# A change to a kernel

A Trainium2 kernel in raw Bass. Each change is traced through the code before it is run; then its result is given, and at the end why.

## The inputs

From the reference program:

~~~python
kernel_name = 'mk_metaformer_d4_conv_nhwc768_r4_ae4983'
~~~

The reference program's inputs, by name, type and shape:

~~~text
x: float32 [4, 16, 16, 192]
L0_conv_qkv_w: float32 [144, 48]
L0_conv_proj_w: float32 [192, 192]
L0_conv_proj_b: float32 [192]
L0_ffn_Wg: float32 [3, 192]
L0_ffn_W1: float32 [3, 192, 768]
L0_ffn_b1: float32 [3, 768]
L0_ffn_W2: float32 [3, 768, 192]
L0_ffn_b2: float32 [3, 192]
L1_conv_w1: complex64 [4, 48, 48]
L1_conv_b1: complex64 [4, 48]
L1_conv_w2: complex64 [4, 48, 48]
L1_conv_b2: complex64 [4, 48]
L1_conv_Wb: float32 [192, 192]
L1_conv_bb: float32 [192]
L1_ffn_w_router: float32 [192, 8]
L1_ffn_wi: float32 [8, 192, 768]
L1_ffn_wo: float32 [8, 768, 192]
L2_conv_w_qkv: float32 [576, 192]
L2_conv_b_qkv: float32 [576]
L2_conv_lora_A: float32 [12, 192]
L2_conv_lora_B: float32 [576, 12]
L2_conv_w_proj: float32 [192, 192]
L2_conv_b_proj: float32 [192]
L2_conv_rel_pos_h: float32 [31, 16]
L2_conv_rel_pos_w: float32 [31, 16]
L2_ffn_Wg: float32 [192, 8]
L2_ffn_W1: float32 [8, 192, 768]
L2_ffn_b1: float32 [8, 768]
L2_ffn_W2: float32 [8, 768, 192]
L2_ffn_b2: float32 [8, 192]
L3_conv_qkv_w: float32 [192, 576]
L3_conv_qkv_b: float32 [576]
L3_conv_FacTu_w: float32 [192, 16]
L3_conv_q_facts_w: float32 [16, 16]
L3_conv_v_facts_w: float32 [16, 16]
L3_conv_FacTv_w: float32 [16, 192]
L3_conv_rel_pos_h: float32 [95, 16]
L3_conv_rel_pos_w: float32 [95, 16]
L3_conv_proj_w: float32 [192, 192]
L3_conv_proj_b: float32 [192]
L3_ffn_Wg: float32 [3, 192]
L3_ffn_W1: float32 [3, 192, 768]
L3_ffn_b1: float32 [3, 768]
L3_ffn_W2: float32 [3, 768, 192]
L3_ffn_b2: float32 [3, 192]
~~~

## The kernel

This version passes the check below. Parts that the changes do not touch are left out, as marked.

~~~python
import itertools
from contextlib import ExitStack
import numpy as np
import concourse.bass as bass
from concourse import mybir
F32 = mybir.dt.float32
F32R = mybir.dt.float32r
I32 = mybir.dt.int32
U32 = mybir.dt.uint32
ALU = mybir.AluOpType
ACT = mybir.ActivationFunctionType
AX_X = mybir.AxisListType.X
P = 128
# ... lines 14 to 16 left out
IMGS = 4
SIDE = 16
IMG_TOK = SIDE * SIDE
TOK = IMGS * IMG_TOK
TILES = TOK // P
HEADS = 12
HD = 16
GROUPS = 3
GH = HEADS // GROUPS
# ... lines 26 to 28 left out
HALF_HEADS = HEADS // 2
# ... lines 30 to 51 left out
class Chain:
    def __init__(self, eng, sem):
        self.eng, self.sem, self.count, self.base = eng, sem, 0, None
    def step(self, ins):
        self.count += 1
        ins.then_inc(self.sem, 1)
        self.eng.wait_ge(self.sem, self.count if self.base is None else self.base + self.count)
    def enter(self, i, per):
        self.before, self.per, self.count, self.base = self.count, per, 0, i * per + self.count
# ... lines 61 to 63 left out
class Net:
    def __init__(self, nc, ctx, dram):
# ... lines 66 to 72 left out
        self.ident = sb("ident", [P, P])
# ... lines 74 to 89 left out
        self.psum = ctx.enter_context(nc.psum_tensor("psum", [P, 8, 512], F32))
        self.rel = self.area[0:HC, 0:2 * SIDE * HC].rearrange("p (n a b) -> p n a b", n=2, a=SIDE)
        self.q_parts = sb("q_parts", [P, HEADS, IMG_TOK], F32R)
# ... lines 93 to 102 left out
        self.q_dram = nc.dram_tensor("q_scratch", [2, 2, 3, HC, IMGS, IMG_TOK], F32, kind="Internal").ap()
        self.k_dram = nc.dram_tensor("k_scratch", [2, 2, HC, IMGS, IMG_TOK], F32, kind="Internal").ap()
# ... lines 105 to 109 left out
        self.o_dram = nc.dram_tensor("o_scratch", [IMGS, HEADS, IMG_TOK, HD], F32, kind="Internal").ap()
    def sb(self, name, shape, dt=F32):
        return self.ctx.enter_context(self.nc.sbuf_tensor(name, shape, dt))
    def sem(self, name):
        self.sems.append(self.nc.alloc_semaphore(name))
        return self.sems[-1]
# ... lines 116 to 130 left out
class Preparation:
    def __init__(self, net, l0, l2, l3, near, fourier):
        self.net, self.l2, self.l3 = net, l2, l3
# ... lines 134 to 158 left out
        self.first = [(net.x_res[:, half * n:half * (n + 1), :], x[:, half * n:half * (n + 1), :]) for n in range(2)]
# ... lines 160 to 168 left out
        ps = self.net.psum
# ... lines 170 to 182 left out
    def low_rank_sums(self, dve):
        ps, done = self.net.psum, self.lowrank_ps
        dve.wait_ge(self.loaded, DMA * len(self.third))
        for k in range(2):
            for piece in range(2):
                dve.wait_ge(done, 2 * k + piece + 1)
                w = self.l2.w[:, k, 288 * piece:288 * (piece + 1)]
                dve.tensor_tensor(w, ps[0:HC, 1 + 2 * k + piece, 0:288], w, ALU.add).then_inc(self.added, 1)
        dve.wait_ge(done, 6)
        for n in range(2):
            dve.tensor_copy(self.fac_mid[:, n, :], ps[0:16, 5, D * n:D * (n + 1)]).then_inc(self.l3_mid, 1)
        for k in range(2):
            for n in range(2):
                dve.wait_ge(done, 8 + 2 * k)
                w = self.l3.w[:, k, 2 * D * n:2 * D * n + D]
                dve.tensor_tensor(w, ps[0:HC, 6 + k, D * n:D * (n + 1)], w, ALU.add).then_inc(self.added, 1)
def load_input(net, near, prep):
    nc = net.nc
    first = DMA * len(prep.first)
    with nc.Block() as block:
        @block.sync
        def _(sp):
            start_loads(net, sp, prep.first[0::2], prep.first_loaded)
            sp.wait_ge(prep.first_loaded, first)
        @block.scalar
        def _(act):
            start_loads(net, act, prep.first[1::2], prep.first_loaded)
        @block.vector
        def _(dve):
            dve.memset(net.eps[:, 0:1], 1e-6)
            dve.memset(net.eps[:, 1:2], 1e-5)
            dve.memset(net.ones[:, :], 1.0)
            dve.memset(net.v_stage[:, :, :, :], 0.0).then_inc(prep.own, 1)
            dve.wait_ge(prep.own, 1)
            dve.memset(net.v_stage[:, :, :, HD:HD + 1], 1.0)
            dve.tensor_copy(net.ones_r[:, :], net.ones[:, :])
        @block.gpsimd
        def _(pool):
            nc.gpsimd.memset(near.padded, 0.0)
def keep_busy(net, pe, products, bank=3):
    for _ in range(products):
        pe.matmul(net.psum[:, bank, 0:P], net.ident[:, :], net.ident[:, :], start=True, stop=True)
# ... lines 225 to 235 left out
class Norm:
    BANKS = (0, 1), (4, 5), (6, 0), (1, 4)
    def __init__(self, net, n, gate=None, split=False):
        tag = f"ln{n}"
        self.net, self.which, self.gate, self.split = net, n % 2, gate, split
# ... lines 241 to 253 left out
        net = self.net
# ... lines 255 to 259 left out
    def normalise(self, dve, q):
        net = self.net
        dve.wait_ge(self.std_ready, q + 1)
        dve.reciprocal(net.rstd[:, 2 * q:2 * q + 2], net.std[:, 2 * q:2 * q + 2]).then_inc(self.rstd_ready, 1)
# ... lines 264 to 278 left out
        net = self.net
# ... lines 280 to 292 left out
    def turn(self, pe, q, banks):
        net = self.net
        for half in range(2):
            for k in range(2):
                ins = pe.transpose(net.psum[0:HC, banks[half], P * k:P * (k + 1)],
                                   net.x_norm[:, 2 * q + k, HC * half:HC * (half + 1)], net.ident[:, :])
            ins.then_inc(self.turned, 1)
    def route(self, pe, q):
        net, gate = self.net, self.gate
# ... lines 302 to 313 left out
        net = self.net
# ... lines 315 to 317 left out
    def take_turned(self, act, q, banks):
        net = self.net
        for half in range(2):
            act.wait_ge(self.turned, 2 * q + half + 1)
            act.copy(net.x_chan[:, half, IMG_TOK * q:IMG_TOK * (q + 1)],
# ... lines 323 to 332 left out
    def split_high(self, act, q):
        net, tiles = self.net, slice(2 * q, 2 * q + 2)
        act.wait_ge(self.normed, q + 1)
        act.copy(net.experts.high[:, tiles, :], net.x_norm[:, tiles, 0:D]).then_inc(self.tokens_high, 1)
    def split_low(self, dve, q):
        net, tiles = self.net, slice(2 * q, 2 * q + 2)
        dve.wait_ge(self.tokens_high, q + 1)
        dve.wait_ge(self.normed, q + 1)
# ... lines 341 to 351 stand in the diff
                start_loads(net, sp, loads, sem)
            if first is not None:
                loads, sem = first
                sp.wait_ge(sem, DMA * len(loads))
        @block.vector
        def _(dve):
            norm.vector(dve)
        @block.scalar
        def _(act):
            norm.scalar(act)
        @block.tensor
        def _(pe):
            norm.tensor(pe)
def start_loads(net, queue, loads, loaded):
    with net.nc.allow_non_contiguous_dma(reason="a few bias rows"):
        for dst, src in loads:
            queue.dma_start(dst, src).then_inc(loaded, DMA)
def need(eng, sem, value):
    if not (isinstance(value, int) and value <= 0):
        eng.wait_ge(sem, value)
class Parts:
    def __init__(self, net):
# ... lines 374 to 381 left out
        after = 2 * SIDE * HC + 8 * TOK
# ... lines 383 to 386 left out
        two, rel_w_high = at(2), at(0)
# ... lines 388 to 392 left out
        self.values = [[of[:, n, :] for n in range(2)] for of in (self.query, *self.rel_values, self.keys)]
KEY = 3
def attention(net, m):
    nc, ps, tag = net.nc, net.psum, m.tag
    sem = net.sem
# ... lines 398 to 409 left out
    exp_done, mix_sb = sem(tag + "_exp_done"), sem(tag + "_mix_chan")
    mixed_sb = sem(tag + "_mixed_sbuf")
# ... lines 412 to 415 left out
    PAIRS = HEADS // 2
    q_parts, k_parts = net.q_parts, net.k_parts
    K0 = 64
    REL = 4
    units = [(kind, half, 0, IMGS) for kind in range(kinds) for half in range(2)]
    of_keys = len(units)
    units += [(KEY, half, 2 * tc, 2 * tc + 2) for tc in range(2) for half in range(2)]
# ... lines 423 to 426 left out
    def store(eng, kind, half, part, first, last, done):
        dst = net.k_dram[part, half] if kind == KEY else net.q_dram[part, half, kind]
        src = (parts.high, parts.low)[part][kind][half]
        src = src.bitcast(F32) if part == 0 else src
        eng.dma_start(dst[:, first:last, :], src.rearrange("p (i t) -> p i t", i=IMGS)[:, first:last, :]).then_inc(done, DMA)
    def load_queries(eng, i, piece):
        half, (first, last) = piece // 2, PIECES[piece]
        for at, part, of in ((0, 0, kinds), (K0, 1, kinds), (QROWS, 0, 1)):
            src = net.q_dram[part, half, 0:of, :, i, :].rearrange("k (c n) t -> (k c) n t", n=HALF_HEADS)
            eng.dma_start(q_parts[at:at + HD * of, first:last, :].bitcast(F32),
                          src[:, first - HALF_HEADS * half:last - HALF_HEADS * half, :]).then_inc(loaded[piece], DMA)
    def load_keys(eng, i, piece):
        half, (first, last) = piece // 2, PIECES[piece]
        for at, part in ((0, 0), (K0, 0), (QROWS, 1)):
            src = net.k_dram[part, half, :, i, :].rearrange("(c n) t -> c n t", n=HALF_HEADS)
            eng.dma_start(k_parts[at:at + HD, first:last, :].bitcast(F32),
                          src[:, first - HALF_HEADS * half:last - HALF_HEADS * half, :]).then_inc(loaded[piece], DMA)
    def take_high(act, first, last):
        for kind, half, i, end in units[first:last]:
            at = slice(IMG_TOK * i, IMG_TOK * end)
            act.copy(parts.high[kind][half][:, at], parts.values[kind][half][:, at]).then_inc(high_sb, 1)
    def take_low(dve, first, last):
        for n in range(first, last):
            kind, half, i, end = units[n]
            at = slice(IMG_TOK * i, IMG_TOK * end)
            dve.wait_ge(high_sb, n + 1)
            dve.tensor_tensor(parts.low[kind][half][:, at], parts.values[kind][half][:, at], parts.high[kind][half][:, at],
# ... lines 454 to 485 left out
    def project_scalar(act):
# ... lines 487 to 493 left out
        for b in range(4):
            act.wait_ge(rel_ps, b + 1)
            act.copy(rel_h[:, :, REL * b:REL * (b + 1), :],
# ... lines 497 to 510 left out
    def project_vector(dve):
        def keys(b):
            half, tc = b % 2, b // 2
            dve.wait_ge(qk_ps, 4 + b + 1)
            dve.tensor_scalar(parts.keys[:, half, 512 * tc:512 * (tc + 1)], ps[0:HC, 4 + b, :],
                              m.bq[:, 1, half:half + 1], 0.25, ALU.add, ALU.mult).then_inc(k_sb, 1)
        def values(first):
            for b in (first, first + 1):
                dve.wait_ge(v_ps, b + 1)
                dve.tensor_tensor(net.v_tok[:, 2 * b:2 * b + 2, :],
                                  ps[:, 2 + b, 0:2 * D].rearrange("p (t c) -> p t c", t=2),
                                  m.bv[:, :, :].to_broadcast([P, 2, D]), ALU.add).then_inc(v_sb, 1)
# ... lines 523 to 568 left out
    with nc.Block() as block:
        @block.sync
        def _(sp):
# ... lines 572 to 577 left out
            def load_image(i, between=()):
                for piece, (first, last) in enumerate(PIECES):
                    sp.wait_ge(scored, i * HEADS + (last - HEADS))
# ... lines 581 to 597 left out
            sp.wait_ge(high_sb, len(units))
            sp.wait_ge(low_sb, len(units))
# ... lines 600 to 607 left out
        def _(pe):
# ... lines 609 to 622 left out
            def score(n, s):
                need(pe, exp_done, 2 * (n - 1))
                for b in range(2):
                    pe.wait_ge((shift_by_vector, shift_ready)[b], n + 1)
                    h = 2 * s + b
                    for k in range(2):
                        out = ps[:, 2 + 2 * (s % 2) + b, IMG_TOK * k:IMG_TOK * (k + 1)].rearrange("p (c t) -> p c t", c=2)
                        keys = slice(P * k, P * (k + 1))
# ... lines 631 to 633 left out
            def turn(quad):
                pe.wait_ge(mix_sb, quad + 1)
                need(pe, mixed_sb, quad)
                for c in range(2):
                    ins = pe.transpose(ps[:, 7, P * c:P * (c + 1)], net.mix_chan[:, P * c:P * (c + 1)], net.ident[:, :])
# ... lines 639 to 655 left out
            def mix_quad(j, g):
                if g < 2:
                    pe.wait_ge(v_set, 2 * j + (g + 1))
                need(pe, mix_sb, j * GROUPS + g)
                for h in range(GH * g, GH * (g + 1)):
                    pe.wait_ge(exp_done, j * HEADS + (h + 1))
# ... lines 662 to 668 left out
            last = IMGS * PAIRS
            mix_quad(IMGS - 1, GROUPS - 2)
            score(last - 1, PAIRS - 1)
# ... lines 672 to 675 left out
        def _(act):
            def exponential(n, s, free):
                need(act, mixed_ps, free)
                for b in range(2):
                    act.wait_ge(scored, 2 * n + (b + 1))
                    act.activation(net.probs_t[s % 3][:, b, :, :].rearrange("p k t -> p (k t)"),
                                   ps[:, 2 + 2 * (s % 2) + b, :], ACT.Exp).then_inc(exp_done, 1)
            def take_mix(quad):
                act.wait_ge(mixed_ps, quad + 1)
                need(act, turned, quad)
                act.copy(net.mix_chan[:, :], ps[:, 6, 0:IMG_TOK]).then_inc(mix_sb, 1)
            def step(i, s):
                early = isinstance(i, int)
                if s % 2 == 0 and (not early or s >= 4):
                    j, g = quad_at(i, s)
                    take_mix(j * GROUPS + g)
                if not early or s >= 1:
                    exponential(i * PAIRS + (s - 1), (s - 1) % PAIRS, i * GROUPS + (s - 2) // 2)
            project_scalar(act)
            for _ in all_steps(act, step):
                pass
            take_mix(IMGS * GROUPS - 2)
            exponential(IMGS * PAIRS - 1, PAIRS - 1, IMGS * GROUPS - 1)
            take_mix(IMGS * GROUPS - 1)
        @block.vector
        def _(dve):
            chain = Chain(dve, own)
            def maximum(i, s):
# ... lines 704 to 706 left out
                ins = dve.tensor_reduce(most, ps[:, 0:2, :].rearrange("p b (c k) -> p (b c) k", c=2), AX_X, ALU.max, negate=True)
                ins.then_inc(max_ready, 1)
                dve.wait_ge(max_ready, n + 1)
                need(dve, scored, 2 * (n - 1))
                dve.tensor_tensor(*shift_of(n, s, 0)).then_inc(shift_by_vector, 1)
            def finish(i, g):
                dve.wait_ge(turned, i * GROUPS + (g + 1))
                heads = ps[:, 7, 0:IMG_TOK].rearrange("p (c n x) -> p c n x", c=2, n=GH)
                inv = net.inv_sum[:, group(g), :]
                chain.step(dve.reciprocal(inv, heads[:, :, :, HD].rearrange("p c n -> p n c")))
                for c in range(2):
                    scale = inv[:, :, c:c + 1].to_broadcast([P, GH, HD])
                    dst = net.mixed[:, tile_of(i, c), HD * GH * g:HD * GH * (g + 1)].rearrange("p t (n x) -> p (t n) x", x=HD)
                    ins = dve.tensor_tensor(dst, heads[:, c, :, 0:HD], scale, ALU.mult)
                ins.then_inc(mixed_sb, 1)
# ... lines 722 to 736 left out
        def _(pool):
            def stage_v(i, side):
                need(pool, mixed_ps, i * GROUPS + (side + 2 - GROUPS))
                heads = slice(HEADS // 2 * side, HEADS // 2 * (side + 1))
# ... lines 741 to 743 left out
            def shift(i, s):
                n = i * PAIRS + s
                pool.wait_ge(max_ready, n + 1)
                need(pool, scored, 2 * (n - 1))
# ... lines 748 to 760 left out
            nc.gpsimd.tensor_tensor(net.x_res[:, :, :], net.x_res[:, :, :],
                                    m.pb[:, :, :].to_broadcast([P, TILES, D]), ALU.add)
# ... lines 763 to 769 left out
            pool.wait_ge(high_sb, len(units))
            pool.wait_ge(low_sb, len(units))
            for _ in all_steps(pool, step, 2):
                pass
class Near:
    RING = 4
    def __init__(self, net):
        area = net.area
        sides = [SIDE + 2 * (g + 1) for g in range(GROUPS)]
        at = 0
        self.keys, self.values = [], []
        for kind in (self.keys, self.values):
            for side in sides:
                kind.append(area[:, at:at + 2 * side * side].rearrange("p (n a b) -> p n a b", n=2, a=side))
                at += 2 * side * side
        self.padded = area[:, 0:at]
        def take(size):
            nonlocal at
            at += size
            return area[:, at - size:at]
# ... lines 790 to 795 stand in the diff
        self.by_vector = net.w1[:, :, :, :].rearrange("p b k f -> p (b k f)").rearrange(each, r=self.RING, s=3)
        self.by_pool = net.w2[:, :, :, :].rearrange("p b k f -> p (b k f)").rearrange(each, r=3, s=3)
QUARTER = IMG_TOK // 4
NEAR_JOBS = [(0, 0), (0, 1), (0, 2), (1, 0), (1, 1), (1, 2)]
def window(padded, g, n, dy, first, rows):
    dil = g + 1
    of = padded[g][:, n, dil * dy + first:dil * dy + first + rows, 0:SIDE]
    part, row, col = of.ap
    return bass.AP(tensor=of.tensor, offset=of.offset, ap=[list(part), [dil, 3], list(row), list(col)])
def near_attention(net, m, near, prep):
    nc, ps, tag = net.nc, net.psum, m.tag
    sem = net.sem
# ... lines 808 to 816 stand in the diff
    RING = near.RING
    JOB_BANKS = 4, 5, 6, 7
# ... lines 819 to 826 stand in the diff
    def unit(n, g, dy):
        return (n * GROUPS + g) * 3 + dy
    def vector_unit(n, g, dy):
        return (n * GROUPS + g) * 2 + dy
    def query_times_keys(eng, out, query, n, g, dy):
        query = query.rearrange("p (s a b) -> p s a b", s=1, a=SIDE).to_broadcast([P, 3, SIDE, SIDE])
        return eng.tensor_tensor(out.rearrange("p s (a b) -> p s a b", a=SIDE), query,
                                 window(near.keys, g, n, dy, 0, SIDE), ALU.mult)
    with nc.Block() as block:
        @block.sync
        def _(sp):
            start_loads(net, sp, prep.third, prep.loaded)
            for n in range(2):
                for g in range(GROUPS):
                    for k in range(2):
                        sp.wait_ge(mixed_sb, 2 * (n * GROUPS + g) + k + 1)
                        i = 2 * n + k
                        src = net.mixed[:, 2 * i:2 * i + 2, :].rearrange("p t c -> p (t c)")[
                            :, 2 * HD * GH * g:2 * HD * GH * (g + 1)].rearrange("p (h x) -> p h x", h=GH)
                        dst = net.o_dram[i, GH * g:GH * (g + 1), :, :].rearrange("h (p t) c -> p h (t c)", t=2)
                        sp.dma_start(dst, src).then_inc(m.stored[n], DMA)
                    if n == 1 and g == 0:
                        sp.wait_ge(m.stored[0], DMA * 2 * GROUPS)
                        for i in range(2):
                            reread_image(net, m, sp, i)
        @block.tensor
        def _(pe):
# ... lines 854 to 872 left out
            def values(job):
                n, part = value_jobs[job]
                bank = VALUE_BANKS[part]
                if n == 0:
                    pe.wait_ge(product_by_vector, 2 * (2 + part + 1))
                else:
                    pe.wait_ge(values_taken, 2 + part)
                for g in (0, 1) if part == 0 else (2,):
                    ins = channels(2, g, n, ps[:, bank, IMG_TOK * (g % 2):IMG_TOK * (g % 2 + 1)])
                ins.then_inc(projected, 1)
            def gather(n, g, dy):
                if dy == 1:
                    u = vector_unit(n, g, dy)
                    pe.wait_ge(product_by_vector, u + 1)
                    products = near.by_vector[:, u % RING - 1:u % RING + 1]
                else:
                    pe.wait_ge(product_by_pool, n * GROUPS + g + 1)
                    products = near.by_pool[:, g:g + 1]
                rows = 3 - dy
                for q in range(4):
                    out = ps[32 * q:32 * (q + 1), LOGIT_BANKS[n][dy - 1], 0:256 * rows].rearrange("p (a x) -> p a x", a=rows)
                    ins = pe.matmul(out[:, :, 0:3 * QUARTER].rearrange("p a (s t) -> p a s t", s=3), near.gather[:, g, :],
                                    products[:, :, :, QUARTER * q:QUARTER * (q + 1)], start=(g == 0), stop=(g == GROUPS - 1))
# ... lines 896 to 904 stand in the diff
                need(pe, weighted, 2 * (w - 1) + half + 1)
                for q in (2 * half, 2 * half + 1):
                    out = ps[:, SPREAD_BANKS[half][q % 2], :].rearrange("p (r x) -> p r x", r=4)[:, :, 0:3 * SIDE]
                    ins = pe.matmul(out.rearrange("p r (s b) -> p s r b", s=3), near.spread[32 * q:32 * (q + 1), g, :],
                                    near.probs[n][32 * q:32 * (q + 1), 3 * dy:3 * dy + 3, :].rearrange("p s (r b) -> p s r b", r=4),
                                    start=True, stop=True)
# ... lines 911 to 929 stand in the diff
                for dy in (1, 2):
# ... lines 931 to 961 stand in the diff
        def _(act):
            def take_query_and_keys(job):
                n, g = NEAR_JOBS[job]
                bank, dil = JOB_BANKS[job % 4], g + 1
                act.wait_ge(projected, job + 1)
                act.copy(near.query[:, g, n, :], ps[:, bank, 0:IMG_TOK]).then_inc(taken, 1)
                act.copy(near.keys[g][:, n, dil:dil + SIDE, dil:dil + SIDE],
                         ps[:, bank, IMG_TOK:2 * IMG_TOK].rearrange("p (a b) -> p a b", a=SIDE)).then_inc(taken, 1)
            def take_values(job):
                n, part = value_jobs[job]
                bank = VALUE_BANKS[part]
                act.wait_ge(projected, jobs + job + 1)
                for g in (0, 1) if part == 0 else (2,):
                    dil = g + 1
                    act.copy(near.values[g][:, n, dil:dil + SIDE, dil:dil + SIDE],
                             ps[:, bank, IMG_TOK * (g % 2):IMG_TOK * (g % 2 + 1)].rearrange("p (a b) -> p a b", a=SIDE)
                             ).then_inc(values_taken, 1)
# ... lines 979 to 1000 stand in the diff
            def product(n, g, dy):
                u = vector_unit(n, g, dy)
                dve.wait_ge(taken, 2 * (n * GROUPS + g) + 2)
                if u >= RING:
                    dve.wait_ge(gathered, 2 * ((u - RING) // 2) + 1)
                query = ps[:, JOB_BANKS[(n * GROUPS + g) % 4], 0:IMG_TOK]
                query_times_keys(dve, near.by_vector[:, u % RING], query, n, g, dy).then_inc(product_by_vector, 1)
            def less(n):
                first = LOGIT_BANKS[n][0]
                logits = ps[:, first:first + 2, :].rearrange("p k x -> p (k x)")[:, 0:3 * 256].rearrange(
                    "p (a x) -> p a x", a=3)[:, :, 0:3 * QUARTER].rearrange("p a (b t) -> p a b t", b=3)
                dve.wait_ge(gathered, 2 * GROUPS * (n + 1))
                dve.tensor_reduce(near.most[n], logits.rearrange("p a b t -> p t a b"), mybir.AxisListType.XY,
                                  ALU.max).then_inc(most_ready, 1)
                dve.wait_ge(most_ready, n + 1)
                most = near.most[n].rearrange("p (a b t) -> p a b t", a=1, b=1).to_broadcast([P, 3, 3, QUARTER])
                dve.tensor_tensor(near.logits[n].rearrange("p (a b) t -> p a b t", a=3), logits, most,
# ... lines 1018 to 1024 stand in the diff
            def weigh(n, g, dy):
                w = unit(n, g, dy)
                if (g, dy) == (0, 0):
                    dve.wait_ge(values_taken, 3 * (n + 1))
                if w < RING:
                    dve.wait_ge(gathered, 2 * ((2 * jobs - RING + w) // 2) + 1)
                else:
                    dve.wait_ge(out_ps, w - RING + 1)
                for half in range(2):
                    first = SPREAD_BANKS[half][0]
                    dve.wait_ge(spread_ps, 2 * w + half + 1)
                    probs = ps[:, first:first + 2, :].rearrange("p k (r x) -> p (k r) x", r=4)[:, :, 0:3 * SIDE]
                    out = near.by_vector[:, w % RING, :, P * half:P * (half + 1)].rearrange("p s (r b) -> p s r b", b=SIDE)
                    dve.tensor_tensor(out, probs.rearrange("p r (s b) -> p s r b", s=3),
                                      window(near.values, g, n, dy, SIDE // 2 * half, SIDE // 2), ALU.mult).then_inc(weighted, 1)
# ... lines 1040 to 1059 left out
                    weigh(1, g, dy)
        @block.gpsimd
        def _(pool):
            for n, g in NEAR_JOBS:
                pool.wait_ge(taken, 2 * (n * GROUPS + g) + 2)
                if n == 1:
                    pool.wait_ge(gathered, 2 * g + 2)
# ... lines 1067 to 1078 stand in the diff
    return buf[:, bass.ds(2 * i, 2), :]
def reread_image(net, m, eng, i):
    src = net.o_dram[i].rearrange("n t c -> (n t c)").rearrange("(t p c) -> p t c", p=P, c=D)
    eng.dma_start(net.mixed[:, 2 * i:2 * i + 2, :], src).then_inc(m.reread[i], DMA)
def attention_output(net, m, norm, start=(), mean=None):
    nc, ps, tag = net.nc, net.psum, m.tag
    turned = net.sem(tag + "_mix_turned")
    turned_sb = net.sem(tag + "_mix_sbuf")
    out_ps = net.sem(tag + "_out_psum")
    out_banks = (4, 5, 6, 2)
    with nc.Block() as block:
        @block.sync
        def _(sp):
            for loads, loaded in start:
                start_loads(net, sp, loads, loaded)
            if m.local:
                sp.wait_ge(m.stored[1], DMA * 2 * GROUPS)
                for i in (2, 3):
                    reread_image(net, m, sp, i)
        @block.tensor
        def _(pe):
            def turn_half(q):
                if m.local:
                    for reread in m.reread[2 * q:2 * q + 2]:
                        pe.wait_ge(reread, DMA)
                for half in range(2):
                    for t in range(4 * q, 4 * q + 4):
                        ins = pe.transpose(ps[0:HC, 2 * q + half, P * (t % 4):P * (t % 4 + 1)],
                                           net.mixed[:, t, HC * half:HC * (half + 1)], net.ident[:, :])
                    ins.then_inc(turned, 1)
            def project(b):
                pe.wait_ge(turned_sb, 2 * (b // 2) + 2)
                for t in (2 * b, 2 * b + 1):
                    for k in range(2):
                        ins = pe.matmul(ps[:, out_banks[b], D * (t % 2):D * (t % 2 + 1)], net.x_chan[:, k, P * t:P * (t + 1)],
                                        m.wp[:, k, :], start=(k == 0), stop=(k == 1))
                ins.then_inc(out_ps, 1)
            turn_half(0)
            if not m.local:
                turn_half(1)
            for b in (0, 1):
                project(b)
            if m.local:
                turn_half(1)
            for b in (2, 3):
                project(b)
            norm.tensor(pe)
        @block.scalar
        def _(act):
            for b in range(4):
                act.wait_ge(turned, b + 1)
                act.copy(net.x_chan[:, b % 2, 512 * (b // 2):512 * (b // 2 + 1)], ps[0:HC, b, :]).then_inc(turned_sb, 1)
            norm.scalar(act)
        @block.vector
        def _(dve):
            for b in range(4):
                dve.wait_ge(out_ps, b + 1)
                res = net.x_res[:, 2 * b:2 * b + 2, :]
                dve.tensor_tensor(res, ps[:, out_banks[b], 0:2 * D].rearrange("p (t c) -> p t c", t=2), res,
                                  ALU.add).then_inc(norm.res_ready, 1)
                dve.wait_ge(norm.res_ready, b + 1)
                norm.stats(dve, b)
                if b > 0:
                    norm.normalise(dve, b - 1)
            norm.normalise(dve, 3)
            if mean is not None:
                for q in range(PAIRS_OF_TILES - 1):
                    dve.wait_ge(norm.x_chan_ready, 2 * q + 2)
                    sum_of_image(net, dve, mean, q)
            if norm.split:
                for q in range(PAIRS_OF_TILES):
                    norm.split_low(dve, q)
# ... lines 1151 to 1177 left out
def fourier_mixer(net, f, before, norm, start=()):
    nc, ps = net.nc, net.psum
# ... lines 1180 to 1190 left out
    out_ps = net.sem("fourier_out_psum")
    ri = "p (r b) -> p r b"
    with nc.Block() as block:
        @block.sync
        def _(sp):
            for loads, loaded in start:
                start_loads(net, sp, loads, loaded)
        @block.tensor
        def _(pe):
# ... lines 1200 to 1229 left out
            for i in range(IMGS):
# ... lines 1231 to 1239 left out
                ins.then_inc(out_ps, 1)
            norm.tensor(pe)
        @block.scalar
        def _(act):
            before.bring_table(act)
            for q in range(IMGS + 1):
                if q < IMGS:
                    before.deviation(act, q)
                if q > 0:
                    for n in (2 * q - 2, 2 * q - 1):
                        act.wait_ge(spec_ps, n + 1)
                        act.copy(f.spec[:, n, :, :], ps[0:HC, n, 0:2 * BINS].rearrange(ri, r=2)).then_inc(spec_sb, 1)
            for q in range(IMGS):
                before.take_turned(act, q, (2 * q, 2 * q + 1))
            for n in range(8):
                act.wait_ge(mid_ps, n + 1)
                for r in range(2):
                    act.activation(f.mid[:, n, r, :], ps[0:HC, n, BINS * r:BINS * (r + 1)], ACT.Relu,
                                   bias=f.b1[:, n % 2, r:r + 1]).then_inc(mid_sb, 1)
            norm.scalar(act)
        @block.vector
        def _(dve):
# ... lines 1262 to 1278 left out
            for i in range(IMGS):
                dve.wait_ge(out_ps, i + 1)
                res = net.x_res[:, 2 * i:2 * i + 2, :]
                dve.tensor_tensor(res, ps[:, 2 * i, 0:2 * D].rearrange("p (t c) -> p t c", t=2), res,
                                  ALU.add).then_inc(norm.res_ready, 1)
# ... lines 1284 to 1289 left out
        def _(pool):
            nc.gpsimd.memset(net.zeros[:, :, :], 0.0).then_inc(zeros_ready, 1)
            nc.gpsimd.wait_ge(zeros_ready, 1)
            every = net.sorted_dram[0:E_MOE * SLOTS_MAX, :].rearrange("(n p) f -> p n f", p=P)
            nc.gpsimd.dma_start(every, net.zeros[:, :, :].to_broadcast([P, E_MOE * SLOTS_MAX // P, ROW])).then_inc(slots_zeroed, DMA)
            nc.gpsimd.dma_start(net.sum_dram[TOK:, :].rearrange("(n p) f -> p n f", p=P),
                                net.zeros[:, :, 0:D].to_broadcast([P, SLOTS_MAX // P, D])).then_inc(slots_zeroed, DMA)
            pool.wait_ge(before.normed, PAIRS_OF_TILES)
            nc.gpsimd.tensor_tensor(net.x_res[:, :, :], net.x_res[:, :, :],
                                    f.bb[:, :, :].to_broadcast([P, TILES, D]), ALU.add).then_inc(bias_in, 1)
            pool.wait_ge(slots_zeroed, 2 * DMA)
def sum_of_image(net, dve, mean, i):
    return dve.tensor_reduce(mean[:, :, i], net.x_chan[:, :, IMG_TOK * i:IMG_TOK * (i + 1)], AX_X, ALU.add)
def top1_feed_forward(net, tag, gate, prep=None, out=None):
    nc, ps, d = net.nc, net.psum, net.dram
    sb, sem = net.sb, net.sem
# ... lines 1306 to 1310 left out
    logits = sb(tag + "_logits", [P, IMGS, E_TOP1])
# ... lines 1312 to 1328 left out
    stored = sem(tag + "_stored") if out is not None else None
    w1_d, w2_d, b1_d, b2_d = (d[f"{tag}_{n}"] for n in ("w1", "w2", "b1", "b2"))
    with nc.Block() as block:
# ... lines 1332 to 1404 left out
        def _(act):
            act.wait_ge(diff_ready, 1)
            act.activation(expd[:, :, :], logits[:, :, :], ACT.Exp).then_inc(exp_ready, 1)
            act.sem_inc(hidden_sb, START)
            with act.Fori(0, IMGS // 2) as j:
                for b in range(2):
                    act.wait_ge(first_loaded[b], j * (2 * DMA) + 2 * DMA)
                    act.wait_ge(y_ps, START + j * 2)
                    for fc in range(FCH):
                        act.wait_ge(hidden_ps, j * (2 * FCH) + (FCH * b + fc // 2 * 2 + 2))
                        act.activation(net.hidden[:, b, fc, 0:IMG_TOK],
                                       ps[:, 3 * b + fc // 2, IMG_TOK * (fc % 2):IMG_TOK * (fc % 2 + 1)],
                                       ACT.Gelu, bias=net.b1[:, b, fc:fc + 1]).then_inc(hidden_sb, 1)
        @block.vector
        def _(dve):
# ... lines 1420 to 1436 left out
            dve.tensor_tensor(logits[:, :, :], logits[:, :, :], most.to_broadcast(each), ALU.subtract).then_inc(diff_ready, 1)
# ... lines 1438 to 1443 left out
            dve.tensor_scalar(pick[:, :], first.rearrange("p i u -> p (i u)"), float(E_TOP1), None, ALU.add).then_inc(picked, 1)
            if prep:
                prep.low_rank_sums(dve)
            with dve.Fori(0, IMGS // 2) as j:
                chain.enter(j, 2)
                for b in range(2):
# ... lines 1450 to 1456 left out
                    dve.scalar_tensor_tensor(out=res, in0=y, scalar=small[:, 2, bass.ds(i, 1), 0], in1=res,
                                             op0=ALU.mult, op1=ALU.add).then_inc(y_added, 1)
# ... lines 1459 to 1501 left out
        ins = pe.matmul(net.psum[0:HC, 2, IMG_TOK * n:IMG_TOK * (n + 1)], m.rel_rows[:, n, :], net.rel_pick[:, :], start=True, stop=True)
# ... lines 1503 to 1510 left out
def moe_feed_forward(net, tag, slots, capacity, gate, norm, following):
    nc, ps, d = net.nc, net.psum, net.dram
    sb, sem, x = net.sb, net.sem, net.experts
# ... lines 1514 to 1520 left out
    logits, expd, number, tmp, kept, before = (
        sb(f"{tag}_{n}", each) for n in ("logits", "expd", "number", "tmp", "kept", "before"))
    hot = sb(tag + "_hot", [P, 2, TILES, E_MOE])
    small = sb(tag + "_small", [P, 5, TILES, 1])
    products = sb(tag + "_products", [P, 2, 2, TILES, E_MOE])
# ... lines 1526 to 1552 left out
    spread_ps = sem(tag + "_spread_psum")
# ... lines 1554 to 1576 left out
    PAIRS = E_MOE // 2
# ... lines 1578 to 1587 left out
    def each_expert(eng, body, first=0, last=E_MOE):
# ... lines 1589 to 1603 left out
    with nc.Block() as block:
# ... lines 1605 to 1647 left out
        def _(pe):
# ... lines 1649 to 1660 left out
            if capacity is not None:
                pe.wait_ge(extra_ready, 1)
                for t in range(TILES):
# ... lines 1664 to 1666 left out
                    for k, size in enumerate((P, D2 + EXTRA)):
                        pe.matmul(ps[0:size, 2 * (t % 3) + k, 0:E_MOE * CAPACITY], net.x_norm[:, t, P * k:P * k + size],
                                  x.spread[:, t % 2, :, :].rearrange("p e c -> p (e c)"), start=True, stop=True).then_inc(spread_ps, 1)
# ... lines 1670 to 1748 left out
        def _(act):
            act.wait_ge(diff_ready, 1)
            act.activation(expd[:, :, :], logits[:, :, :], ACT.Exp).then_inc(exp_ready, 1)
            act.sem_inc(hidden_sb, HIDDEN_BANKS)
            def high_w1(r, e, b):
                act.wait_ge(w1_loaded[b], pair(r, e, b) * (W1_LOADS * DMA) + W1_LOADS * DMA)
                act.copy(w1_parts[:, 0:3:2, :], net.w1[:, b, :, :]).then_inc(high_ready, 1)
            def high_rows(r, e):
# ... lines 1757 to 1759 left out
                act.copy(x_parts[0:D2, 2, :], rows_of(e, 1)).then_inc(high_ready, 1)
# ... lines 1761 to 1763 left out
            if capacity is not None:
                high_w1(0, 0, 0)
                for t in range(TILES):
                    act.wait_ge(spread_ps, 2 * t + 1)
# ... lines 1768 to 1792 left out
        def _(dve):
# ... lines 1794 to 1829 left out
            dve.tensor_tensor(K, A, B, ALU.add).then_inc(hot_ready, 1)
# ... lines 1831 to 1845 left out
            if capacity is not None:
# ... lines 1847 to 1850 left out
                for t in range(TILES + 1):
# ... lines 1852 to 1858 left out
                    if t > 0:
                        dve.wait_ge(spread_ps, 2 * t)
# ... lines 1861 to 1876 left out
            if capacity is None:
                step(dve.tensor_copy(before[:, :, :], counts[1]))
                reach = 1
                src, dst = before, kept
                while reach < TILES:
                    dve.tensor_copy(dst[:, 0:reach, :], src[:, 0:reach, :])
                    step(dve.tensor_tensor(dst[:, reach:, :], src[:, reach:, :], src[:, 0:TILES - reach, :], ALU.add))
                    src, dst, reach = dst, src, 2 * reach
# ... lines 1885 to 1911 left out
            def know_rows(r, e, b):
# ... lines 1913 to 1923 left out
                dve.scalar_tensor_tensor(out=row_index[:, b, :], in0=row_token[:, b, :], scalar=float(ABSENT),
                                         in1=trash[:, :], op0=ALU.add, op1=ALU.min).then_inc(row_known, 1)
            def results(r, e, b):
# ... lines 1927 to 1930 left out
                for bank, chunks in ((6, 2), (7, CHUNKS - 2)):
# ... lines 1932 to 1935 left out
                    if with_bias:
                        dve.tensor_tensor(y, sums, net.b2[0:R, b:b + 1, :].to_broadcast([R, chunks, D]), ALU.add).then_inc(bias_added, 1)
                        dve.wait_ge(bias_added, 2 * job(r, e) + (bank - 5))
                    for c in range(first, first + chunks):
                        size = sizes[c]
                        src = x.y[0:size, b, c, :] if with_bias else sums[0:size, c - first, :]
                        ins = dve.tensor_scalar(x.y[0:size, b, c, :], src, row_weight[0:size, b, c:c + 1], None, ALU.mult)
                    ins.then_inc(y_sb, 1)
            def results_of_last(r):
# ... lines 1945 to 1949 left out
                for c, size in enumerate(sizes):
                    dve.wait_ge(last_ps, r * CHUNKS + (c + 1))
                    y, src = x.y[0:size, b, c, :], products_of_last(c, size)
                    if with_bias:
                        dve.tensor_tensor(y, src, net.b2[0:size, b, :], ALU.add).then_inc(last_biased, 1)
                        dve.wait_ge(last_biased, r * CHUNKS + (c + 1))
                        src = y
                    dve.tensor_scalar(y, src, row_weight[0:size, b, c:c + 1], None, ALU.mult).then_inc(last_sb, 1)
# ... lines 1958 to 1960 left out
            def one_round(r):
                if capacity is None:
# ... lines 1963 to 1970 left out
                    dve.tensor_tensor(to_row[:, :, :], row, w, ALU.add).then_inc(rows_picked, 1)
# ... lines 1972 to 1999 left out
        def _(pool):
            def add_rows(r, e, b):
                is_last = isinstance(e, int) and e == E_MOE - 1
                for c, size in enumerate(sizes):
                    if is_last:
                        pool.wait_ge(last_sb, r * CHUNKS + (c + 1))
                        pool.sem_inc(round_begun, 1)
                    elif c != 1:
                        pool.wait_ge(y_sb, START + 2 * job(r, e) + (2 if c else 1))
                        pool.sem_inc(round_begun, 1)
                    pool.indirect_dma_start(net.sum_dram[:, :], bass.IndirectOffsetOnAxis(ap=row_index[0:size, b, c:c + 1], axis=0),
                                            x.y[0:size, b, c, :], None, compute_op=ALU.add).then_inc(y_added, DMA)
                pool.wait_ge(y_added, job(r, e) * ADDS + ADDS)
                pool.sem_inc(added, 1)
            def one_round(r):
                if capacity is None:
                    pool.wait_ge(rows_picked, r + 1)
                    pool.sem_inc(round_begun, 1)
                    for t in range(TILES):
                        for k in range(2):
                            pool.indirect_dma_start(net.sorted_dram[:, :], bass.IndirectOffsetOnAxis(ap=to_row[:, k, t:t + 1], axis=0),
                                                    net.x_norm[:, t, :], None).then_inc(dispatched, DMA)
                each_expert(pool, lambda e, b: add_rows(r, e, b), 0, E_MOE - 2)
                for e in (E_MOE - 2, E_MOE - 1):
                    add_rows(r, e, e % 2)
            pool.wait_ge(sum_begun, DMA)
            each_round(pool, one_round)
def metaformer(nc, dram, out):
    with ExitStack() as ctx:
        net = Net(nc, ctx, dram)
        l0, l2, l3 = (Mixer(net, t) for t in ("l0", "l2", "l3"))
        fourier = Fourier(net)
        near = Near(net)
# ... lines 2033 to 2035 left out
        layer_norm(net, norm, first=(prep.second, prep.loaded_second), start=[(prep.second, prep.loaded_second)])
# ... lines 2037 to 2065 left out
    for first in (HD, 64 + HD):
# ... lines 2067 to 2148 left out
~~~

## The check

Each version is built for the chip and then run in the instruction-level simulator with its race detector on. The run must end, and the outputs must be finite and agree with the reference within bounds. A version can fail by a data race, a semaphore race, a deadlock, NaN or inf, wrong values, a read of memory that it has not written, or a refusal by the build. The simulator fills memory that was never written with NaN and refuses most reads of bytes that still belong to an earlier tile. The race detector takes semaphore waits and drains, with what follows from them, as order. Queue order serves between TensorE's matmuls and transposes, except in the row-tile case below; on another engine it does not order a compute instruction's write after an earlier compute instruction's read, whatever the distance. It also counts as data races, when nothing orders them, two engines on one PSUM bank and 32-partition quadrant, reads included; two matmuls from different row tiles of one tiling mode into one bank and quadrant; and two Pool instructions in which different Q7 cores both read or both write the same 16 partitions, the cores being counted from each operand's start partition. A wait on an engine's compute instruction covers its earlier compute instructions. Most reads of SBUF or PSUM bytes last written under another tensor's name are refused, padding included.

## Change 1, to the kernel above

~~~diff
--- before.py
+++ after.py
@@ -341,11 +341,6 @@
         dve.tensor_tensor(net.experts.low[:, tiles, :], net.x_norm[:, tiles, 0:D], net.experts.high[:, tiles, :], ALU.subtract)
 def layer_norm(net, norm, first=None, start=()):
     with net.nc.Block() as block:
-        if first is not None:
-            @block.gpsimd
-            def _(pool):
-                net.nc.gpsimd.memset(net.q_parts[32:64, :, :].bitcast(F32), 0.0)
-                net.nc.gpsimd.memset(net.q_parts[64:128, :, :].bitcast(F32), 0.0)
         @block.sync
         def _(sp):
             for loads, sem in start:
@@ -790,6 +785,7 @@
         self.query = take(GROUPS * 2 * IMG_TOK).rearrange("p (g n t) -> p g n t", g=GROUPS, n=2)
         self.logits, self.probs = ([take(9 * QUARTER).rearrange("p (s t) -> p s t", s=9) for _ in range(2)] for _ in range(2))
         self.most, self.inverse = ([take(QUARTER) for _ in range(2)] for _ in range(2))
+        self.out = [take(IMG_TOK) for _ in range(2)]
         self.gather = take(GROUPS * 32).rearrange("p (g r) -> p g r", g=GROUPS)
         self.spread = take(GROUPS * P).rearrange("p (g c) -> p g c", g=GROUPS)
         each = "p (r s t) -> p r s t"
@@ -808,9 +804,11 @@
     projected, taken, values_taken = (sem(f"{tag}_{n}") for n in ("projected", "taken", "values_taken"))
     product_by_vector, product_by_pool = sem(tag + "_product_by_vector"), sem(tag + "_product_by_pool")
     gathered, most_ready, less_most = (sem(f"{tag}_{n}") for n in ("gathered", "most_ready", "less_most"))
-    exp_done, total_ps, inverse_ready = (sem(f"{tag}_{n}") for n in ("exp_done", "total_psum", "inverse_ready"))
+    exp_done, total_ps, total_ready, inverse_ready = (
+        sem(f"{tag}_{n}") for n in ("exp_done", "total_psum", "total_ready", "inverse_ready"))
     probs_ready = sem(tag + "_probs_ready")
-    spread_ps, weighted, pair_summed, summed = (sem(f"{tag}_{n}") for n in ("spread_psum", "weighted", "pair_summed", "summed"))
+    spread_ps, weighted, summed = (sem(f"{tag}_{n}") for n in ("spread_psum", "weighted", "summed"))
+    out_sb, out_turned = sem(tag + "_out_sbuf"), sem(tag + "_out_turned")
     out_ps, mixed_sb = sem(tag + "_collected"), sem(tag + "_mixed_sbuf")
     m.stored = [sem(f"{tag}_stored{n}") for n in range(2)]
     m.reread = [sem(f"{tag}_reread{i}") for i in range(IMGS)]
@@ -819,8 +817,8 @@
     LOGIT_BANKS = (0, 1), (2, 3)
     SPREAD_BANKS = (0, 1), (4, 5)
     VALUE_BANKS = 6, 7
-    TOTAL = slice(256, 256 + QUARTER)
-    OUT_BANKS = 6, 7
+    TOTAL = slice(256, 256 + 3 * QUARTER)
+    OUT_BANK, TURNED_BANK = 6, 7
     SUMMED = range(2 * GROUPS * 3 - 1)
     value_jobs = [(n, part) for n in range(2) for part in range(2)]
     jobs = len(NEAR_JOBS)
@@ -896,9 +894,9 @@
                 ins.then_inc(gathered, 1)
             def total(n):
                 pe.wait_ge(exp_done, n + 1)
-                for s in range(9):
-                    ins = pe.matmul(ps[:, LOGIT_BANKS[n][1], TOTAL], net.ident[:, :], near.logits[n][:, s, :],
-                                    start=(s == 0), stop=(s == 8))
+                for dy in range(3):
+                    ins = pe.matmul(ps[:, LOGIT_BANKS[n][1], TOTAL], net.ident[:, :], near.logits[n][:, 3 * dy:3 * dy + 3, :],
+                                    start=(dy == 0), stop=(dy == 2))
                 ins.then_inc(total_ps, 1)
             def spread(n, g, dy, half):
                 w = unit(n, g, dy)
@@ -911,19 +909,24 @@
                 ins.then_inc(spread_ps, 1)
             def collect(n, g, dy):
                 w = unit(n, g, dy)
-                if w in SUMMED:
-                    pe.wait_ge(summed, w + 1)
-                else:
-                    pe.wait_ge(weighted, 2 * w + 2)
                 if dy == 0:
-                    need(pe, mixed_sb, 2 * (n * GROUPS + g))
-                last = 0 if w in SUMMED else 2
+                    need(pe, out_sb, n * GROUPS + g)
+                pe.wait_ge(weighted, 2 * w + 2)
+                last = 1 if w in SUMMED else 2
                 for s in range(last + 1):
-                    products = near.by_vector[:, w % RING, s, :].rearrange("p (t x) -> p x t", x=2)
-                    for t in range(2):
-                        ins = pe.matmul(ps[:, OUT_BANKS[t], 0:P], products[:, t, :], net.ident[:, :],
-                                        start=(dy == 0 and s == 0), stop=(dy == 2 and s == last))
+                    if s == 1 and w in SUMMED:
+                        pe.wait_ge(summed, w + 1)
+                    ins = pe.matmul(ps[:, OUT_BANK, 0:IMG_TOK], net.ident[:, :], near.by_vector[:, w % RING, s, :],
+                                    start=(dy == 0 and s == 0), stop=(dy == 2 and s == last))
                 ins.then_inc(out_ps, 1)
+            def turn_out(n, g):
+                done = n * GROUPS + g
+                pe.wait_ge(out_sb, done + 1)
+                need(pe, mixed_sb, 2 * done)
+                out = near.out[done % 2].rearrange("p (t x) -> p x t", x=2)
+                for t in range(2):
+                    ins = pe.transpose(ps[:, TURNED_BANK, P * t:P * (t + 1)], out[:, t, :], net.ident[:, :])
+                ins.then_inc(out_turned, 1)
             for job in range(4):
                 query_and_keys(job)
             for g in range(GROUPS):
@@ -931,31 +934,33 @@
                     gather(0, g, dy)
                 if g < 2:
                     query_and_keys(4 + g)
-            values(0)
             for dy in (1, 2):
                 gather(1, 0, dy)
+            values(0)
             values(1)
             total(0)
-            values(2)
             for dy in (1, 2):
                 gather(1, 1, dy)
+            values(2)
             values(3)
             pe.wait_ge(probs_ready, 1)
             spread(0, 0, 0, 0)
             for dy in (1, 2):
                 gather(1, 2, dy)
             units = [(n, g, dy) for n in range(2) for g in range(GROUPS) for dy in range(3)]
-            for w in range(len(units) + 2):
+            for w in range(len(units) + 3):
                 if w < len(units):
                     n, g, dy = units[w]
                     if w == 9:
                         pe.wait_ge(probs_ready, 2)
                     for half in range(1 if w == 0 else 0, 2):
                         spread(n, g, dy, half)
-                if w >= 2:
+                if 2 <= w < len(units) + 2:
                     if w == 2:
                         pe.wait_ge(values_taken, 2 * GROUPS)
                     collect(*units[w - 2])
+                if w >= 3 and units[w - 3][2] == 2:
+                    turn_out(*units[w - 3][0:2])
                 if w == 5:
                     total(1)
         @block.scalar
@@ -979,22 +984,28 @@
             def exponential(n):
                 act.wait_ge(less_most, n + 1)
                 act.activation(near.logits[n], near.logits[n], ACT.Exp, scale=0.25).then_inc(exp_done, 1)
+            def take_sum(n, g):
+                done = n * GROUPS + g
+                act.wait_ge(out_ps, 3 * done + 3)
+                need(act, out_turned, done - 1)
+                act.copy(near.out[done % 2], ps[:, OUT_BANK, 0:IMG_TOK]).then_inc(out_sb, 1)
             def take_out(n, g):
-                act.wait_ge(out_ps, 3 * (n * GROUPS + g) + 3)
+                act.wait_ge(out_turned, n * GROUPS + g + 1)
                 for k in range(2):
                     i = 2 * n + k
-                    src = ps[:, OUT_BANKS[0]:OUT_BANKS[1] + 1, 64 * k:64 * (k + 1)].rearrange("p t (h c) -> p t h c", h=GH)
+                    src = ps[:, TURNED_BANK, 0:2 * P].rearrange("p (t k h c) -> p k t h c", t=2, k=2, h=GH)[:, k]
                     dst = net.mixed[:, 2 * i:2 * i + 2, :].rearrange("p t c -> p (t c)")[
                         :, 2 * HD * GH * g:2 * HD * GH * (g + 1)].rearrange("p (h t c) -> p t h c", h=GH, t=2)
                     act.copy(dst, src).then_inc(mixed_sb, 1)
             act.activation(net.table_in[:, :], net.eps[:, 0:1], ACT.Exp)
             for job in range(jobs):
                 take_query_and_keys(job)
-            for n in range(2):
-                for job in (2 * n, 2 * n + 1):
-                    take_values(job)
-                exponential(n)
+            exponential(0)
+            for job in range(len(value_jobs)):
+                take_values(job)
+            exponential(1)
             for n, g in NEAR_JOBS:
+                take_sum(n, g)
                 take_out(n, g)
         @block.vector
         def _(dve):
@@ -1018,7 +1029,10 @@
                                   ALU.subtract).then_inc(less_most, 1)
             def divide(n):
                 dve.wait_ge(total_ps, n + 1)
-                dve.reciprocal(near.inverse[n], ps[:, LOGIT_BANKS[n][1], TOTAL]).then_inc(inverse_ready, 1)
+                dve.tensor_reduce(near.inverse[n], ps[:, LOGIT_BANKS[n][1], TOTAL].rearrange("p (s t) -> p t s", s=3), AX_X,
+                                  ALU.add).then_inc(total_ready, 1)
+                dve.wait_ge(total_ready, n + 1)
+                dve.reciprocal(near.inverse[n], near.inverse[n]).then_inc(inverse_ready, 1)
                 dve.wait_ge(inverse_ready, n + 1)
                 inverse = near.inverse[n].rearrange("p (s t) -> p s t", s=1).to_broadcast([P, 9, QUARTER])
                 dve.tensor_tensor(near.probs[n], near.logits[n], inverse, ALU.mult).then_inc(probs_ready, 1)
@@ -1067,12 +1081,11 @@
                 query_times_keys(nc.gpsimd, near.by_pool[:, g], near.query[:, g, n, :], n, g, 2).then_inc(product_by_pool, 1)
             nc.gpsimd.tensor_tensor(net.x_res[:, :, :], net.x_res[:, :, :],
                                     m.pb[:, :, :].to_broadcast([P, TILES, D]), ALU.add)
+            nc.gpsimd.memset(net.q_parts[:, :, :].bitcast(F32), 0.0)
             for w in SUMMED:
                 products = near.by_vector[:, w % RING]
                 pool.wait_ge(weighted, 2 * w + 2)
-                nc.gpsimd.tensor_tensor(products[:, 0, :], products[:, 0, :], products[:, 1, :], ALU.add).then_inc(pair_summed, 1)
-                pool.wait_ge(pair_summed, w + 1)
-                nc.gpsimd.tensor_tensor(products[:, 0, :], products[:, 0, :], products[:, 2, :], ALU.add).then_inc(summed, 1)
+                nc.gpsimd.tensor_tensor(products[:, 1, :], products[:, 1, :], products[:, 2, :], ALU.add).then_inc(summed, 1)
 def tile_of(i, k):
     return bass.ds(2 * i + k, 1)
 def tiles_of(buf, i):
~~~

### Trace

1. Hunks, in order.
 - `layer_norm` loses its Pool block with the memsets of `q_parts[32:64]` and `[64:128]`.
 - `Near` gains `self.out`, two 256-column slices of `area`, so `gather` and `spread` move up by 512 columns.
 - Semaphores `total_ready`, `out_sb`, `out_turned` are added; `pair_summed` goes.
 - `TOTAL` becomes columns 256:448; output banks become `OUT_BANK` 6 and `TURNED_BANK` 7.
 - `total` uses 3 matmuls of 192 columns.
 - `collect` accumulates into bank 6 with `net.ident` stationary; `turn_out` transposes into bank 7.
 - PE order: `values(0)` and `values(2)` move after gathers; the loop has 21 trips.
 - ACT: `exponential(0)` comes before all `take_values`; `take_sum` is new and `take_out` is rewritten.
 - DVE: `divide` reduces, then inverts in place.
 - Pool: memset of all `q_parts`, then one addition per unit instead of two.

2. `q_parts`. Does a reader lose its zeros? The new memset covers 0:128, a superset of the old rows. `load_queries` and the score matmuls belong to `attention`, a separate block. The removed block held no wait or increment. The operand starts at partition 0 and is SBUF, so Pool may write it. In `near_attention` the memset precedes every `summed` increment, so PE's waits on `summed` also cover it. Whether any `prep` load or table is placed in `q_parts` is in left-out lines; no printed line puts one there.

3. `area` space. Keys and values take 2·2·(324+400+484) = 4832 columns. Query 1536 gives 6368, logits and probs 2304 give 8672, most and inverse 256 give 8928, out 512 gives 9440, gather 96 and spread 384 give 9920. `Parts` has `after = 3072 + 8192` = 11264, which suggests an area at least that long. The declaration is not printed, nor is any other tenant of 9408:9920. `padded` was fixed before the takes and is unchanged.

4. `total`. `near.logits[n][:, 3*dy:3*dy+3, :]` gives 192 columns, and so does `TOTAL`; 448 is under 512. The logits of dy=2 occupy columns 0:192 of the same bank, so is the clearing start harmful? It comes after `exp_done`, hence after `less_most`, when those logits have been read. The sum over dy leaves s in 0..2; the reduction over "p t s" along X yields [P, 64], matching `near.inverse[n]`. `reciprocal` in place waits for `total_ready` at n+1. Spreads into banks 0 and 1 wait for `probs_ready`, so the PSUM read in `divide` is finished.

5. PE order before the loop. `gather(1,0,1)` has u=7 and needs `product_by_vector` 8 and gathered 3 on the DVE side; jobs 0..3 are projected and `gather(0,1,1)` is earlier. It does not need values. `values(0)` waits for 6 products (bank 6, job 2), `values(1)` for 8 (bank 7). `total(0)` needs `exp_done` 1: ACT has only the six query jobs before `exponential(0)`, which needs `less(0)` and gathered 6, all reached. ACT then takes values. `values(2)` waits for `values_taken` 2 and `values(3)` for 3, which jobs 0 and 1 supply. `exponential(1)` needs gathered 12; PE reaches `gather(1,2,..)` after `values(3)` and `probs_ready` 1, none of which needs `exponential(1)`. The DVE sequence is left out and unchanged; no new PE wait in this stretch asks more of it.

6. `projected`: are counts still matched to jobs? Query jobs 4 and 5 stay before values, so `jobs + job + 1` still names the right producer.

7. `collect`, w=0. PE waits for weighted 2, reads slot s=0, then waits for summed 1 and reads s=1. Pool writes only s=1 (1 plus 2). Products 0 and 1+2 are added in PSUM, the full sum. At w=17, outside `SUMMED` (range 17), `last=2` reads all three. Starts and stops are at dy=0,s=0 and dy=2,s=last. Is Pool's write racing PE's s=0 read? They touch different s.
 Slot reuse at w=4: DVE waits for out_ps 1, which follows PE's reads and, through summed 1, Pool's.
 Removing the `pair_summed` wait is safe, since the remaining addition does not depend on an earlier Pool result.

8. Bank 6. With ident stationary the result is the products with channels on partitions, 256 columns. The group stays open across spreads (banks 0,1,4,5), `turn_out` (7) and `total(1)` (3), all other banks. The Trainium skill's PSUM page limits a start's clearing to its own 2 KiB bank. First use follows `values_taken` 6 at w=2, so ACT has finished with 6 and 7. The job products that read those banks are also done, by `values`' waits.

9. Handshake, by hand. w=4 collects unit 2, out_ps=3; ACT `take_sum(0)` copies to out[0], out_sb=1. w=5: `collect` of unit 3 needs out_sb 1, satisfied; `turn_out(0)` writes bank 7, out_turned=1; then `total(1)`. ACT has already passed `exponential(1)` before `take_sum(0)`, as it previously did before `take_out(0)`, which the old `mixed_sb` wait needed equally. So no new cycle appears there.
 w=8: unit 6 needs out_sb 2; `take_sum(1)` follows `take_out(0)`, which needs out_turned 1, present. `turn_out(1)` needs mixed_sb 2, present after `take_out(0)`.
 Done=2: `take_sum` writes out[0] after out_turned 1, so its earlier reader has finished.
 w=19 collects unit 17; w=20 runs `turn_out(1,2)`. Six turns, six sums: nothing is left waiting.

10. Bank 7 between engines: PE writes done+1 only after mixed_sb 2(done+1), when both ACT copies are complete; ACT reads after out_turned. The two transposes lie in columns 0:128 and 128:256, and nothing accumulates there.

11. Layout. `out[:, t, :]` takes tokens 2p+t, as the old `products[:, t, :]` did. The transpose puts channels in columns, 64 per image. `"p (t k h c) -> p k t h c"` has 2·2·4·16 = 256 and `[:, k]` picks offset 64k: the same elements as `64 * k:64 * (k + 1)` of the two old banks. Destination and source are both p,t,h,c, three free dimensions.

12. First writes: out is written fully by `take_sum` before `turn_out`; inverse by the reduction before the reciprocal; `mixed` as before. fp32 operands of 192 and 256 moving columns are within 512.

13. Weighing. No printed line gives a fault. The riskiest new access is ACT's overwrite of `near.out[done % 2]` and PE's reuse of bank 6; `need(act, out_turned, done - 1)` and `need(pe, out_sb, n * GROUPS + g)` close them. What remains open is placement: other tenants of `area` 9408:9920 or of `q_parts` in unprinted lines. The forecast is a pass.

Verdict before the run: it passes the check (chance of passing: 82 in 100).

### Result

The version passed the check. It also gave the right result on a Trainium2 chip.

## Why change 1 passed

A near version failed with a data race:

~~~text
RaceCondition: Serialization hazard (Pool instruction with Q7 core 6 writing SBUF partitions 96-111 then Pool instruction with Q7 core 0 writing SBUF partitions 96-111): the earlier instruction is Pool instruction #13 and engine Pool is only synchronized with Pool instructions through #9 when the current instruction issues; two Q7 cores both reading, or both writing, the same 16 SBUF partitions at the same time can corrupt data and hang the Pool engine (seen on trn2 hardware). Make the Pool engine wait for the earlier instruction's completion before it issues the current one.
Earlier instruction:
[cut]
~~~

From that version to this one:

~~~diff
--- before.py
+++ after.py
@@ -809,5 +809,5 @@
     probs_ready = sem(tag + "_probs_ready")
     spread_ps, weighted, summed = (sem(f"{tag}_{n}") for n in ("spread_psum", "weighted", "summed"))
-    cleared, out_sb, out_turned = (sem(f"{tag}_{n}") for n in ("cleared", "out_sbuf", "out_turned"))
+    out_sb, out_turned = sem(tag + "_out_sbuf"), sem(tag + "_out_turned")
     out_ps, mixed_sb = sem(tag + "_collected"), sem(tag + "_mixed_sbuf")
     m.stored = [sem(f"{tag}_stored{n}") for n in range(2)]
@@ -1082,6 +1082,5 @@
             nc.gpsimd.tensor_tensor(net.x_res[:, :, :], net.x_res[:, :, :],
                                     m.pb[:, :, :].to_broadcast([P, TILES, D]), ALU.add)
-            nc.gpsimd.memset(net.q_parts[96:P, :, :].bitcast(F32), 0.0).then_inc(cleared, 1)
-            pool.wait_ge(cleared, 1)
+            nc.gpsimd.memset(net.q_parts[:, :, :].bitcast(F32), 0.0)
             for w in SUMMED:
                 products = near.by_vector[:, w % RING]
~~~

The easiest place to break is the zeroing of `q_parts`, which change 1 puts behind other Pool work. The passing line, `nc.gpsimd.memset(net.q_parts[:, :, :].bitcast(F32), 0.0)`, starts at partition 0. Cores are counted from the operand's start, so core k writes 16k to 16k+15 there. The `net.x_res[:, :, :]` addition just before it has the same split, so no two cores write the same 16 partitions and no wait is needed between the two.

The near version wrote `net.q_parts[96:P, :, :]`. Core 0 then writes partitions 96-111, which core 6 writes in a start-0 instruction. The message names exactly these: core 6, then core 0, on 96-111, with Pool synchronized only through #9 while the earlier instruction is #13. The earlier one is likely the `x_res` addition; the message does not quote it. `pool.wait_ge(cleared, 1)` stood after the memset, so it ordered only what followed.

The rule comes from the check and the message. The Trainium skill's GPSIMD page also says consecutive Pool instructions are no barrier between cores.

The removed memsets at 32 and 64 do not clash with each other: their partitions are disjoint. The earlier Pool work, the memset of `near.padded` in `load_input`, stands in a Block of its own.

The trace in hindsight. The forecast was right. Step 2 comes nearest the real risk: it records that the operand "starts at partition 0". It uses this only for legality, never compares core splits with the neighbouring `x_res` addition, and step 13 ranks other accesses as riskiest, so the central reason is only half given. Recounted: the slices that `Near` takes from `area` end at column 9920, the loop has 21 trips, and six sums meet six turns. Steps 2, 3 and 5 rested partly on left-out lines: other users of `q_parts`, the size and tenants of `area`, and the vector engine's order. The simulator pass settles those doubts for the checker, and the separate chip run gave the right result.

To carry over. When a Pool write is moved or its partition range changed, count the Q7 cores from each operand's start and compare with the Pool instructions before it; a differing start that makes two cores both read or both write the same 16 partitions needs a completion wait or an explicit drain before the later instruction, not after it.
